# A change to a kernel

A Trainium2 kernel in Tile. Each change is traced through the code before it is run; then its result is given, and at the end why.

## The inputs

From the reference program:

~~~python
kernel_name = 'mk_seq_postln_d1_jaxref_r4_21fde0'
_drawn_inputs = setup_inputs
def setup_inputs(seed: int=0):
    np.random.seed(seed)
    _w = jnp.asarray
    def _L0_attn_setup():
        import jax, jax.numpy as jnp
        import numpy as np
        D_MODEL = 512
        NUM_HEADS = 16
        HEAD_DIM = D_MODEL // NUM_HEADS
        def _rotary(x, head_dim):
            T = x.shape[-2]
            pos = jnp.arange(T, dtype=jnp.float32)[:, None]
            dim = jnp.arange(head_dim // 2, dtype=jnp.float32)[None, :]
            angle = pos * (1.0 / jnp.power(10000.0, 2.0 * dim / head_dim))
            cos = jnp.cos(angle)
            sin = jnp.sin(angle)
            x1 = x[..., :head_dim // 2]
            x2 = x[..., head_dim // 2:]
            return jnp.concatenate([x1 * cos - x2 * sin, x2 * cos + x1 * sin], axis=-1)
        key = jax.random.key(seed)
        ks = jax.random.split(key, 9)
        B, T, D, H, HD = (2, 512, D_MODEL, NUM_HEADS, HEAD_DIM)
        s = 1.0 / np.sqrt(D)
        return {'x': jax.random.normal(ks[0], (B, T, D), jnp.float32), 'Wq': jax.random.normal(ks[1], (D, D), jnp.float32) * s, 'bq': jnp.zeros((D,), jnp.float32), 'Wk': jax.random.normal(ks[2], (D, HD), jnp.float32) * s, 'bk': jnp.zeros((HD,), jnp.float32), 'Wv': jax.random.normal(ks[3], (D, HD), jnp.float32) * s, 'bv': jnp.zeros((HD,), jnp.float32), 'Wo': jax.random.normal(ks[4], (D, D), jnp.float32) * s, 'bo': jnp.zeros((D,), jnp.float32)}
    _L0_attn_in = _L0_attn_setup()
    def _L0_ffn_setup():
        import jax, jax.numpy as jnp
        import numpy as np
        EPS = 1e-08
        def _quantize(w):
            gamma = jnp.mean(jnp.abs(w))
            return jnp.clip(jnp.round(w / (gamma + EPS)), -1.0, 1.0)
        def _bitlinear(x, w):
            return jnp.matmul(x, _quantize(w).T)
        key = jax.random.key(seed)
        k1, k2, k3, k4 = jax.random.split(key, 4)
        d, h = (512, 1408)
        x = jax.random.normal(k1, (4, 512, d), dtype=jnp.float32)
        w1 = jax.random.normal(k2, (h, d), dtype=jnp.float32)
        w2 = jax.random.normal(k3, (h, d), dtype=jnp.float32)
        w3 = jax.random.normal(k4, (d, h), dtype=jnp.float32)
        return {'x': x, 'w1': w1, 'w2': w2, 'w3': w3}
    _L0_ffn_in = _L0_ffn_setup()
    _d = {'L0_attn_x': _L0_attn_in['x'], 'L0_attn_Wq': _L0_attn_in['Wq'], 'L0_attn_bq': _L0_attn_in['bq'], 'L0_attn_Wk': _L0_attn_in['Wk'], 'L0_attn_bk': _L0_attn_in['bk'], 'L0_attn_Wv': _L0_attn_in['Wv'], 'L0_attn_bv': _L0_attn_in['bv'], 'L0_attn_Wo': _L0_attn_in['Wo'], 'L0_attn_bo': _L0_attn_in['bo'], 'L0_ffn_w1': _L0_ffn_in['w1'], 'L0_ffn_w2': _L0_ffn_in['w2'], 'L0_ffn_w3': _L0_ffn_in['w3']}
    _x0 = _d['L0_attn_x']
    _d['L0_attn_x'] = jax.random.normal(jax.random.fold_in(jax.random.key(seed), 1), (4, 512, 512), dtype=_x0.dtype)
    del _x0
    return _d
def setup_inputs(seed=0):
    import zlib
    import numpy as np
    out = dict(_drawn_inputs(seed))
    spreads = {'L0_attn_bq': (0.0, 0.553),
     'L0_attn_bk': (0.0, 0.764),
     'L0_attn_bv': (0.0, 0.1),
     'L0_attn_bo': (0.0, 0.1)}
    factors = {}
    for name, (base, spread) in spreads.items():
        noise = np.random.default_rng([zlib.crc32(name.encode()), seed]).standard_normal(out[name].shape)
        drawn = base * np.exp(spread * noise) if base else spread * noise
        out[name] = jnp.asarray(drawn.astype(out[name].dtype))
    for name, factor in factors.items():
        out[name] = (out[name] * factor).astype(out[name].dtype)
    return out
~~~

## The kernel

This version passes the check below.

~~~python
from contextlib import ExitStack
import concourse.bass as bass
import concourse.tile as tile
from concourse import mybir
from concourse.bass import ts
from concourse.masks import make_identity
from concourse._compat import with_exitstack
F32 = mybir.dt.float32
F32R = mybir.dt.float32r
BF16 = mybir.dt.bfloat16
AF = mybir.ActivationFunctionType
ALU = mybir.AluOpType
AX = mybir.AxisListType
PSUM = bass.MemoryType.PSUM
DRAM = bass.MemoryType.DRAM
P = 128
HD = 32
HALF = HD // 2
LN_EPS = 1e-5
Q_EPS = 1e-8
@with_exitstack
def postln_block(
    ctx: ExitStack,
    tc: tile.TileContext,
    x: bass.AP,
    xT: bass.AP,
    wq: bass.AP,
    bq: bass.AP,
    wkv: bass.AP,
    bkv: bass.AP,
    wo: bass.AP,
    bo: bass.AP,
    wf: bass.AP,
    cos: bass.AP,
    sin: bass.AP,
    out: bass.AP,
):
    nc = tc.nc
    B, T, D = x.shape
    NC = D // P
    NT = T // P
    NF = wf.shape[1]
    NG = P // HD
    SCALE = 1.0 / float(HD) ** 0.5
    W = 512
    const = ctx.enter_context(tc.tile_pool(name="const", bufs=1))
    small = ctx.enter_context(tc.tile_pool(name="small", bufs=2))
    work = ctx.enter_context(tc.tile_pool(name="work", bufs=2))
    xp = ctx.enter_context(tc.tile_pool(name="xp", bufs=9))
    t8 = ctx.enter_context(tc.tile_pool(name="t8", bufs=4))
    hp = ctx.enter_context(tc.tile_pool(name="hp", bufs=15))
    wp = ctx.enter_context(tc.tile_pool(name="wp", bufs=4))
    esp = ctx.enter_context(tc.tile_pool(name="esp", bufs=4))
    dram = ctx.enter_context(tc.tile_pool(name="dram", bufs=1, space=DRAM))
    ps_sc = ctx.enter_context(tc.tile_pool(name="ps_sc", bufs=2, space=PSUM))
    ps_acc = ctx.enter_context(tc.tile_pool(name="ps_acc", bufs=1, space=PSUM))
    ps_mm = ctx.enter_context(tc.tile_pool(name="ps_mm", bufs=2, space=PSUM))
    def mm(out, lhsT, rhs, start, stop):
        tc.keep_in_program_order(nc.tensor.matmul(out, lhsT=lhsT, rhs=rhs, start=start, stop=stop))
    def transpose(out, in_, identity):
        tc.keep_in_program_order(nc.tensor.transpose(out, in_, identity))
    ident = const.tile([P, P], F32, name="ident")
    make_identity(nc, ident)
    ones = const.tile([P, P], F32, name="ones")
    nc.gpsimd.memset(ones, 1.0)
    ones_r = const.tile([P, P], F32R, name="ones_r")
    nc.gpsimd.memset(ones_r.bitcast(F32), 1.0)
    eps_t = const.tile([P, 1], F32, name="eps_t")
    nc.gpsimd.memset(eps_t, LN_EPS)
    wkv_sb = const.tile([P, NC, P], F32, name="wkv_sb")
    wq_sb = const.tile([P, NC, D], F32, name="wq_sb")
    wo_sb = const.tile([P, NC, D], F32, name="wo_sb")
    bq_sb = const.tile([P, NC], F32, name="bq_sb")
    bkv_sb = const.tile([P, 1], F32, name="bkv_sb")
    bo_sb = const.tile([P, D], F32, name="bo_sb")
    cos_sb = const.tile([P, T], F32, name="cos_sb")
    sin_sb = const.tile([P, T], F32, name="sin_sb")
    def load_xT(b):
        t = t8.tile([P, NC, T], F32, tag="t8", name="xT")
        for c in range(NC):
            nc.sync.dma_start(out=t[:, c, :], in_=xT[b, :, c, :])
        return t
    nc.sync.dma_start(out=wkv_sb, in_=wkv.rearrange("(c p) m -> p c m", p=P))
    xTs = {0: load_xT(0)}
    nc.sync.dma_start(out=bkv_sb, in_=bkv)
    nc.sync.dma_start(out=bq_sb, in_=bq)
    nc.sync.dma_start(out=cos_sb, in_=cos)
    nc.sync.dma_start(out=sin_sb, in_=sin)
    for c in range(NC):
        nc.sync.dma_start(out=wq_sb[:, c, :], in_=wq[ts(c, P), :])
    kept = [[dram.tile([P, W], F32R, name=f"w{m}_{f}") for f in range(NF)] for m in range(3)]
    def quantized(m):
        part = small.tile([P, NF], F32, tag="part", name="part")
        raws = []
        for f in range(NF):
            raw = hp.tile([P, W], F32, tag="h", name="raw")
            nc.sync.dma_start(out=raw, in_=wf[m, f])
            junk = small.tile([P, W], BF16, tag="junk", name="junk", bufs=1)
            nc.scalar.activation(junk, raw, AF.Abs, accum_out=part[:, f : f + 1])
            raws.append(raw)
        yield
        row = small.tile([P, 1], F32, tag="row", name="row")
        nc.vector.tensor_reduce(row, part, AX.X, ALU.add)
        pg = ps_mm.tile([P, 1], F32, tag="mm", name="pg")
        mm(pg, ones, row, True, True)
        gamma = small.tile([P, 1], F32, tag="gamma", name="gamma")
        nc.vector.tensor_scalar(gamma, pg, 1.0 / (NF * W * P), Q_EPS, ALU.mult, ALU.add)
        hi = small.tile([P, 1], F32, tag="hi", name="hi")
        lo = small.tile([P, 1], F32, tag="lo", name="lo")
        nc.vector.tensor_scalar(hi, gamma, 0.5, None, ALU.mult)
        nc.vector.tensor_scalar(lo, gamma, -0.5, None, ALU.mult)
        yield
        for f, raw in enumerate(raws):
            neg = small.tile([P, W], BF16, tag="neg", name="neg")
            nc.vector.tensor_scalar(neg, raw, lo, None, ALU.is_lt)
            q = wp.tile([P, W], F32R, tag="q", name="q", bufs=2)
            nc.vector.scalar_tensor_tensor(q, raw, hi, neg, ALU.is_gt, ALU.subtract)
            nc.sync.dma_start(out=kept[m][f].bitcast(F32), in_=q.bitcast(F32))
            if f % 2:
                yield
    swap = [(i + HALF) % HD for i in range(HD)]
    class Batch:
        pass
    def project_in(b, s):
        if b not in xTs:
            xTs[b] = load_xT(b)
        xTb = xTs.pop(b)
        s.kT = work.tile([P, T], F32, tag="kT", name="kT")
        pk = ps_mm.tile([P, T], F32, tag="mm", name="pk")
        for c in range(NC):
            mm(pk, wkv_sb[:, c, :], xTb[:, c, :], c == 0, c == NC - 1)
        kv = work.tile([P, T], F32, tag="rot_a", name="kv")
        sw = work.tile([P, T], F32, tag="rot_b", name="sw")
        nc.scalar.activation(kv, pk, AF.Identity, bias=bkv_sb)
        yield
        n = P - HD
        cs = work.tile([P, T], F32, tag="rot_c", name="cs", bufs=1)
        nc.gpsimd.tensor_tensor(cs[0:n], kv[0:n], cos_sb[0:n], ALU.mult)
        nc.vector.stream_shuffle(sw[0:n], kv[0:n], swap)
        nc.vector.tensor_tensor(sw[0:n], sw[0:n], sin_sb[0:n], ALU.mult)
        nc.vector.tensor_tensor(s.kT[0:n], cs[0:n], sw[0:n], ALU.add)
        nc.vector.tensor_tensor(s.kT[n:P], cs[0:HD], sw[0:HD], ALU.add)
        s.qT = t8.tile([P, NC, T], F32, tag="t8", name="qT")
        s.q_ready = 0
        for c in range(NC):
            pq = ps_mm.tile([P, T], F32, tag="mm", name="pq")
            for d in range(NC):
                mm(pq, wq_sb[:, d, ts(c, P)], xTb[:, d, :], d == 0, d == NC - 1)
            r = work.tile([P, T], F32, tag="rot_a", name="r")
            w = work.tile([P, T], F32, tag="rot_b", name="w")
            nc.scalar.activation(r, pq, AF.Identity, bias=bq_sb[:, c : c + 1])
            nc.vector.stream_shuffle(w, r, swap)
            nc.gpsimd.tensor_tensor(r, r, cos_sb, ALU.mult)
            nc.vector.tensor_tensor(w, w, sin_sb, ALU.mult)
            nc.vector.tensor_tensor(s.qT[:, c, :], r, w, ALU.add)
            if c == 0:
                pv = ps_mm.tile([P, NT, HD], F32, tag="mm", name="pv")
                for t in range(NT):
                    transpose(pv[:, t, :], kv[n:P, ts(t, P)], ident[n:P, n:P])
                s.v = work.tile([P, NT, HD], F32, tag="v", name="v")
                nc.scalar.copy(s.v, pv)
            s.q_ready = c + 1
            yield
    def maxima(s):
        mx = work.tile([P, NC, NG, NT], F32, tag="mx", name="mx")
        s.negm = [None] * NC
        def spread(c):
            pm = ps_mm.tile([NG * NT, P], F32, tag="mm", name="pm")
            transpose(pm, mx[:, c].rearrange("p i t -> p (i t)"), ident)
            mH = small.tile([NG * NT, P], F32R, tag="mH", name="mH")
            mL = small.tile([NG * NT, P], F32R, tag="mL", name="mL")
            nc.scalar.mul(mH, pm, -1.0)
            nc.vector.scalar_tensor_tensor(mL, pm, -1.0, mH.bitcast(F32), ALU.mult, ALU.subtract)
            s.negm[c] = work.tile([P, T], F32R, tag="negm", name="negm", bufs=5)
            for i in range(NG):
                for n, m in enumerate((mH, mL)):
                    nc.sync.dma_start(
                        out=s.negm[c].bitcast(F32)[HD * i + n : HD * i + n + 1, :].rearrange(
                            "o (t k) -> o t k", k=P
                        ),
                        in_=m.bitcast(F32)[ts(i, NT), :],
                    )
        for c in range(NC):
            for t in range(NT):
                assert s.q_ready > c
                for j in range(2):
                    ps = ps_sc.tile([P, 2, T], F32, tag="sc", name="ps")
                    for i in range(2):
                        rows = ts(2 * j + i, HD)
                        mm(ps[:, i, :], s.qT[rows, c, ts(t, P)], s.kT[rows, :], True, True)
                    nc.vector.tensor_reduce(mx[:, c, 2 * j : 2 * j + 2, t], ps, AX.X, ALU.max)
                if t == 1 and c > 0:
                    spread(c - 1)
                yield
        s.spread_last = lambda: spread(NC - 1)
    def attend(s):
        s.ctxT = t8.tile([P, NC, T], F32, tag="t8", name="ctxT")
        acc, den = {}, {}
        def scores(c, t):
            pss = []
            for j in range(2):
                ps = ps_sc.tile([P, 2, T], F32, tag="sc", name="ps")
                pss.append(ps)
                for i in range(2):
                    rows = ts(2 * j + i, HD)
                    mm(ps[:, i, :], s.kT[rows, ts(t, P)], s.qT[rows, c, :], True, False)
            for j, ps in enumerate(pss):
                for i in range(2):
                    rows = slice(HD * (2 * j + i), HD * (2 * j + i) + 2)
                    mm(ps[:, i, :], ones_r[rows, :], s.negm[c][rows, :], False, True)
            es = []
            for ps in pss:
                e = esp.tile([P, 2, T], F32, tag="es", name="es")
                nc.scalar.activation(e, ps, AF.Exp, scale=SCALE)
                es.append(e)
            return es
        def weigh(c, t, es):
            if t == 0:
                acc[c] = ps_acc.tile([P, T], F32, tag="acc", name="acc")
                den[c] = ps_acc.tile([P, T], F32, tag="den", name="den")
            for a, left in ((acc[c], s.v[:, t, :]), (den[c], ones[:, 0:HD])):
                for i in range(NG):
                    mm(a[ts(i, HD), :], left, es[i // 2][:, i % 2, :], t == 0, t == NT - 1)
            if t == NT - 1:
                rden = work.tile([P, T], F32, tag="rden", name="rden")
                nc.scalar.copy(rden, den[c])
                nc.scalar.copy(s.ctxT[:, c, :], acc[c])
                nc.vector.reciprocal(rden, rden)
                nc.vector.tensor_tensor(s.ctxT[:, c, :], s.ctxT[:, c, :], rden, ALU.mult)
        last = None
        for c in range(NC):
            for t in range(NT):
                es = scores(c, t)
                if last is not None:
                    weigh(*last)
                last = (c, t, es)
                yield
        weigh(*last)
        yield
    def layernorm(hs, mv):
        rstd = small.tile([P, NT], F32, tag="rstd", name="rstd")
        nc.scalar.activation(rstd, mv[:, :, 1], AF.Sqrt, bias=eps_t)
        nc.vector.reciprocal(rstd, rstd)
        for t, h in enumerate(hs):
            nc.vector.tensor_scalar(
                h, h, mv[:, t, 0:1], rstd[:, t : t + 1], ALU.subtract, ALU.mult
            )
    def stats(h, mv, t):
        st = small.tile([P, 6], F32, tag="st", name="st", bufs=4)
        nc.vector.bn_stats(st, h)
        nc.vector.bn_aggr(mv[:, t, :], st)
    def project_out(b, s):
        s.x = []
        for t in range(NT):
            xt = xp.tile([P, D], F32, tag="x", name="xt")
            nc.sync.dma_start(out=xt, in_=x[b, ts(t, P), :])
            nc.gpsimd.tensor_tensor(xt, xt, bo_sb, ALU.add)
            s.x.append(xt)
        mv = small.tile([P, NT, 2], F32, tag="mv", name="mv")
        for t in range(NT):
            po = ps_mm.tile([P, D], F32, tag="mm", name="po")
            for c in range(NC):
                mm(po, s.ctxT[:, c, ts(t, P)], wo_sb[:, c, :], c == 0, c == NC - 1)
            nc.vector.tensor_tensor(s.x[t], s.x[t], po, ALU.add)
            stats(s.x[t], mv, t)
            if t == NT - 1:
                layernorm(s.x, mv)
            yield
    def split(head, tail, whole):
        nc.scalar.copy(head, whole)
        nc.vector.tensor_tensor(tail, whole, head.bitcast(F32), ALU.subtract)
    def feed_forward(b, s):
        y = [work.tile([P, NC, T], F32R, tag=f"y{i}", name=f"y{i}", bufs=1) for i in range(2)]
        for t in range(NT):
            pt = ps_mm.tile([P, NC, P], F32, tag="mm", name="pt")
            for c in range(NC):
                transpose(pt[:, c, :], s.x[t][:, ts(c, P)], ident)
            split(y[0][:, :, ts(t, P)], y[1][:, :, ts(t, P)], pt)
            yield
        mv = small.tile([P, NT, 2], F32, tag="mv2", name="mv2")
        half = (NF + 1) // 2
        for fs in (range(half), range(half, NF)):
            h = []
            for f in fs:
                ps = []
                for m in range(2):
                    w = wp.tile([P, NC, P], F32R, tag="wg", name="wg")
                    nc.sync.dma_start(
                        out=w.bitcast(F32).rearrange("p c m -> p (c m)"),
                        in_=kept[m][f].bitcast(F32),
                    )
                    g = ps_mm.tile([P, T], F32, tag="mm", name="gu")
                    for c in range(NC):
                        for i, part in enumerate(y):
                            mm(g, w[:, c, :], part[:, c, :], c == 0 and i == 0, c == NC - 1 and i == 1)
                    ps.append(g)
                    if m == 0:
                        th = work.tile([P, T], F32, tag="th", name="th")
                        nc.scalar.activation(th, g, AF.Tanh, scale=0.5)
                        yield
                hw = work.tile([P, T], F32, tag="hw", name="hw")
                nc.vector.scalar_tensor_tensor(hw, th, 1.0, ps[1], ALU.add, ALU.mult)
                parts = [hp.tile([P, T], F32R, tag="h", name=f"h{i}") for i in range(2)]
                split(*parts, hw)
                h.append(parts)
                yield
            w3 = []
            for f in fs:
                w = wp.tile([P, W], F32R, tag="wd", name="wd", bufs=7)
                nc.sync.dma_start(out=w.bitcast(F32), in_=kept[2][f].bitcast(F32))
                w3.append(w)
            for t in range(NT):
                po = ps_mm.tile([P, D], F32, tag="mm", name="po")
                for n, w in enumerate(w3):
                    for i in range(2):
                        mm(
                            po,
                            h[n][i][:, ts(t, P)],
                            w,
                            n == 0 and i == 0,
                            n == len(w3) - 1 and i == 1,
                        )
                nc.vector.scalar_tensor_tensor(s.x[t], po, 0.5, s.x[t], ALU.mult, ALU.add)
                if fs[0]:
                    stats(s.x[t], mv, t)
                    if t == NT - 1:
                        layernorm(s.x, mv)
                        for u in range(NT):
                            nc.sync.dma_start(out=out[b, ts(u, P), :], in_=s.x[u])
                yield
    def chain(*gens):
        for g in gens:
            yield from g
    def take(gen, n=1):
        for _ in range(n):
            next(gen, None)
    batches = [Batch() for _ in range(B)]
    weights = chain(*(quantized(m) for m in range(3)))
    first = project_in(0, batches[0])
    take(first, 3)
    take(weights)
    nc.sync.dma_start(out=wo_sb, in_=wo.rearrange("(c p) m -> p c m", p=P))
    nc.sync.dma_start(out=bo_sb, in_=bo.partition_broadcast(P))
    fill = chain(first, project_in(1, batches[1]))
    for b in range(B):
        s = batches[b]
        for n, _ in enumerate(maxima(s)):
            take(fill)
            if b == 0 and n > 3:
                take(weights)
        take(fill)
        s.spread_last()
        take(fill, 2)
        for _ in attend(s):
            take(fill)
            take(weights)
        take(fill)
        for _ in project_out(b, s):
            take(fill)
        if b + 1 < B:
            fill = chain(
                fill,
                *([project_in(b + 2, batches[b + 2])] if b + 2 < B else []),
                feed_forward(b, s),
            )
    for _ in chain(fill, feed_forward(B - 1, batches[B - 1])):
        pass
def kernel(
    L0_attn_x, L0_attn_Wq, L0_attn_bq, L0_attn_Wk, L0_attn_bk, L0_attn_Wv, L0_attn_bv,
    L0_attn_Wo, L0_attn_bo, L0_ffn_w1, L0_ffn_w2, L0_ffn_w3,
):
    import numpy as np
    import concourse.bacc as bacc
    from concourse.bass_utils import run_bass_kernel_spmd
    f32 = np.float32
    B, T, D = L0_attn_x.shape
    F = L0_ffn_w1.shape[0]
    NC, NF = D // P, F // P
    pos = np.arange(T, dtype=f32)[:, None]
    dim = np.arange(HALF, dtype=f32)[None, :]
    angle = pos * (f32(1.0) / np.power(f32(10000.0), f32(2.0) * dim / f32(HD)))
    c, s = np.cos(angle).T, np.sin(angle).T
    cos = np.tile(np.concatenate([c, c]), (P // HD, 1))
    sin = np.tile(np.concatenate([-s, s]), (P // HD, 1))
    def tiles(w):
        return np.asarray(w).reshape(NF, P, NC, P).transpose(0, 3, 2, 1).reshape(NF, P, D)
    wk, wv = np.asarray(L0_attn_Wk), np.asarray(L0_attn_Wv)
    bk, bv = np.asarray(L0_attn_bk), np.asarray(L0_attn_bv)
    ins = {
        "x": L0_attn_x,
        "xT": np.asarray(L0_attn_x).reshape(B, T, NC, P).transpose(0, 3, 2, 1),
        "wq": L0_attn_Wq,
        "bq": np.asarray(L0_attn_bq).reshape(-1, P).T,
        "wkv": np.concatenate([wk, wk, wk, wv], axis=1),
        "bkv": np.concatenate([bk, bk, bk, bv])[:, None],
        "wo": L0_attn_Wo,
        "bo": L0_attn_bo,
        "wf": np.stack(
            [tiles(L0_ffn_w1), tiles(L0_ffn_w2), np.asarray(L0_ffn_w3).T.reshape(NF, P, D)]
        ),
        "cos": cos,
        "sin": sin,
    }
    nc = bacc.Bacc("TRN2", target_bir_lowering=False, num_devices=1)
    arrays, args = {}, []
    for name, a in ins.items():
        a = np.ascontiguousarray(a)
        arrays[f"in_{name}"] = a
        args.append(
            nc.dram_tensor(f"in_{name}", a.shape, mybir.dt.from_np(a.dtype), kind="ExternalInput").ap()
        )
    args.append(nc.dram_tensor("out_0", L0_attn_x.shape, F32, kind="ExternalOutput").ap())
    with tile.TileContext(nc) as tc:
        postln_block(tc, *args)
    r = run_bass_kernel_spmd(nc, [arrays], core_ids=[0])
    return r.results[0]["out_0"]
~~~

## The check

Each version is built for the chip and then run in the instruction-level simulator with its race detector on. The run must end, and the outputs must be finite and agree with the reference within bounds. A version can fail by a data race, a semaphore race, a deadlock, NaN or inf, wrong values, a read of memory that it has not written, or a refusal by the build. The simulator fills memory that was never written with NaN and refuses most reads of bytes that still belong to an earlier tile. Tile gives a tile its slot at its first write; tiles of one tag take their slots in the order in which the code first writes them, while other ready work may be reordered; a deadlock over slots is found when the kernel is built.

## Change 1, to the kernel above

~~~diff
--- before.py
+++ after.py
@@ -46,15 +46,14 @@
     const = ctx.enter_context(tc.tile_pool(name="const", bufs=1))
     small = ctx.enter_context(tc.tile_pool(name="small", bufs=2))
     work = ctx.enter_context(tc.tile_pool(name="work", bufs=2))
-    xp = ctx.enter_context(tc.tile_pool(name="xp", bufs=9))
-    t8 = ctx.enter_context(tc.tile_pool(name="t8", bufs=4))
-    hp = ctx.enter_context(tc.tile_pool(name="hp", bufs=15))
+    xp = ctx.enter_context(tc.tile_pool(name="xp", bufs=8))
+    hp = ctx.enter_context(tc.tile_pool(name="hp", bufs=14))
     wp = ctx.enter_context(tc.tile_pool(name="wp", bufs=4))
-    esp = ctx.enter_context(tc.tile_pool(name="esp", bufs=4))
+    esp = ctx.enter_context(tc.tile_pool(name="esp", bufs=6))
     dram = ctx.enter_context(tc.tile_pool(name="dram", bufs=1, space=DRAM))
     ps_sc = ctx.enter_context(tc.tile_pool(name="ps_sc", bufs=2, space=PSUM))
     ps_acc = ctx.enter_context(tc.tile_pool(name="ps_acc", bufs=1, space=PSUM))
-    ps_mm = ctx.enter_context(tc.tile_pool(name="ps_mm", bufs=2, space=PSUM))
+    ps_mm = ctx.enter_context(tc.tile_pool(name="ps_mm", bufs=3, space=PSUM))
     def mm(out, lhsT, rhs, start, stop):
         tc.keep_in_program_order(nc.tensor.matmul(out, lhsT=lhsT, rhs=rhs, start=start, stop=stop))
     def transpose(out, in_, identity):
@@ -75,13 +74,15 @@
     bo_sb = const.tile([P, D], F32, name="bo_sb")
     cos_sb = const.tile([P, T], F32, name="cos_sb")
     sin_sb = const.tile([P, T], F32, name="sin_sb")
+    class Batch:
+        pass
+    batches = [Batch() for _ in range(B)]
     def load_xT(b):
-        t = t8.tile([P, NC, T], F32, tag="t8", name="xT")
+        batches[b].xT = work.tile([P, NC, T], F32, tag="xT", name="xT", bufs=1)
         for c in range(NC):
-            nc.sync.dma_start(out=t[:, c, :], in_=xT[b, :, c, :])
-        return t
+            nc.sync.dma_start(out=batches[b].xT[:, c, :], in_=xT[b, :, c, :])
     nc.sync.dma_start(out=wkv_sb, in_=wkv.rearrange("(c p) m -> p c m", p=P))
-    xTs = {0: load_xT(0)}
+    load_xT(0)
     nc.sync.dma_start(out=bkv_sb, in_=bkv)
     nc.sync.dma_start(out=bq_sb, in_=bq)
     nc.sync.dma_start(out=cos_sb, in_=cos)
@@ -109,50 +110,54 @@
         lo = small.tile([P, 1], F32, tag="lo", name="lo")
         nc.vector.tensor_scalar(hi, gamma, 0.5, None, ALU.mult)
         nc.vector.tensor_scalar(lo, gamma, -0.5, None, ALU.mult)
-        yield
         for f, raw in enumerate(raws):
+            if f % 2 == 0:
+                yield
             neg = small.tile([P, W], BF16, tag="neg", name="neg")
-            nc.vector.tensor_scalar(neg, raw, lo, None, ALU.is_lt)
-            q = wp.tile([P, W], F32R, tag="q", name="q", bufs=2)
+            (nc.gpsimd if m < 2 else nc.vector).tensor_scalar(neg, raw, lo, None, ALU.is_lt)
+            q = wp.tile([P, W], F32R, tag="wg", name="q")
             nc.vector.scalar_tensor_tensor(q, raw, hi, neg, ALU.is_gt, ALU.subtract)
             nc.sync.dma_start(out=kept[m][f].bitcast(F32), in_=q.bitcast(F32))
-            if f % 2:
-                yield
     swap = [(i + HALF) % HD for i in range(HD)]
-    class Batch:
-        pass
-    def project_in(b, s):
-        if b not in xTs:
-            xTs[b] = load_xT(b)
-        xTb = xTs.pop(b)
-        s.kT = work.tile([P, T], F32, tag="kT", name="kT")
+    def rotated(outs, src, bias, r, n, pool):
+        w = work.tile([P, T], F32, tag="rot_b", name="w")
+        a = work.tile([P, T], F32, tag="rot_c", name="a", bufs=1)
+        if pool:
+            nc.gpsimd.tensor_tensor(a[0:n], r[0:n], cos_sb[0:n], ALU.mult)
+        else:
+            nc.vector.scalar_tensor_tensor(a[0:n], src[0:n], bias[0:n], cos_sb[0:n], ALU.add, ALU.mult)
+        nc.vector.stream_shuffle(w[0:n], r[0:n], swap)
+        nc.vector.tensor_tensor(w[0:n], w[0:n], sin_sb[0:n], ALU.mult)
+        for out, rows in outs:
+            nc.vector.tensor_tensor(out, a[rows], w[rows], ALU.add)
+    def project_in(b):
+        s = batches[b]
+        n = P - HD
         pk = ps_mm.tile([P, T], F32, tag="mm", name="pk")
         for c in range(NC):
-            mm(pk, wkv_sb[:, c, :], xTb[:, c, :], c == 0, c == NC - 1)
+            mm(pk, wkv_sb[:, c, :], s.xT[:, c, :], c == 0, c == NC - 1)
+            if c == 1:
+                yield 1.8
         kv = work.tile([P, T], F32, tag="rot_a", name="kv")
-        sw = work.tile([P, T], F32, tag="rot_b", name="sw")
         nc.scalar.activation(kv, pk, AF.Identity, bias=bkv_sb)
-        yield
-        n = P - HD
-        cs = work.tile([P, T], F32, tag="rot_c", name="cs", bufs=1)
-        nc.gpsimd.tensor_tensor(cs[0:n], kv[0:n], cos_sb[0:n], ALU.mult)
-        nc.vector.stream_shuffle(sw[0:n], kv[0:n], swap)
-        nc.vector.tensor_tensor(sw[0:n], sw[0:n], sin_sb[0:n], ALU.mult)
-        nc.vector.tensor_tensor(s.kT[0:n], cs[0:n], sw[0:n], ALU.add)
-        nc.vector.tensor_tensor(s.kT[n:P], cs[0:HD], sw[0:HD], ALU.add)
-        s.qT = t8.tile([P, NC, T], F32, tag="t8", name="qT")
+        s.kT = work.tile([P, T], F32, tag="kT", name="kT")
+        rotated(
+            [(s.kT[0:n], slice(0, n)), (s.kT[n:P], slice(0, HD))], pk, bkv_sb, kv, n, b == 0
+        )
+        yield 1.8
+        s.qT = work.tile([P, NC, T], F32, tag="qT", name="qT")
         s.q_ready = 0
         for c in range(NC):
             pq = ps_mm.tile([P, T], F32, tag="mm", name="pq")
             for d in range(NC):
-                mm(pq, wq_sb[:, d, ts(c, P)], xTb[:, d, :], d == 0, d == NC - 1)
+                mm(pq, wq_sb[:, d, ts(c, P)], s.xT[:, d, :], d == 0, d == NC - 1)
+                if d == 1:
+                    yield 1.8
             r = work.tile([P, T], F32, tag="rot_a", name="r")
-            w = work.tile([P, T], F32, tag="rot_b", name="w")
             nc.scalar.activation(r, pq, AF.Identity, bias=bq_sb[:, c : c + 1])
-            nc.vector.stream_shuffle(w, r, swap)
-            nc.gpsimd.tensor_tensor(r, r, cos_sb, ALU.mult)
-            nc.vector.tensor_tensor(w, w, sin_sb, ALU.mult)
-            nc.vector.tensor_tensor(s.qT[:, c, :], r, w, ALU.add)
+            rotated(
+                [(s.qT[:, c, :], slice(0, P))], pq, bq_sb[:, c : c + 1], r, P, b == 0
+            )
             if c == 0:
                 pv = ps_mm.tile([P, NT, HD], F32, tag="mm", name="pv")
                 for t in range(NT):
@@ -160,83 +165,90 @@
                 s.v = work.tile([P, NT, HD], F32, tag="v", name="v")
                 nc.scalar.copy(s.v, pv)
             s.q_ready = c + 1
-            yield
-    def maxima(s):
-        mx = work.tile([P, NC, NG, NT], F32, tag="mx", name="mx")
-        s.negm = [None] * NC
-        def spread(c):
-            pm = ps_mm.tile([NG * NT, P], F32, tag="mm", name="pm")
-            transpose(pm, mx[:, c].rearrange("p i t -> p (i t)"), ident)
-            mH = small.tile([NG * NT, P], F32R, tag="mH", name="mH")
-            mL = small.tile([NG * NT, P], F32R, tag="mL", name="mL")
-            nc.scalar.mul(mH, pm, -1.0)
-            nc.vector.scalar_tensor_tensor(mL, pm, -1.0, mH.bitcast(F32), ALU.mult, ALU.subtract)
-            s.negm[c] = work.tile([P, T], F32R, tag="negm", name="negm", bufs=5)
+            yield 1.8
+        if b + 1 < B:
+            load_xT(b + 1)
+    def maxima(b, c, t):
+        s = batches[b]
+        assert s.q_ready > c
+        if t == 0:
+            s.mx = small.tile([P, NG, NT], F32, tag="mx", name="mx")
+        for j in range(2):
+            ps = ps_sc.tile([P, 2, T], F32, tag="sc", name="ps")
+            for i in range(2):
+                rows = ts(2 * j + i, HD)
+                mm(ps[:, i, :], s.qT[rows, c, ts(t, P)], s.kT[rows, :], True, True)
+            nc.vector.tensor_reduce(s.mx[:, 2 * j : 2 * j + 2, t], ps, AX.X, ALU.max)
+    def spread(b, c):
+        s = batches[b]
+        pm = ps_mm.tile([NG * NT, P], F32, tag="mm", name="pm")
+        transpose(pm, s.mx.rearrange("p i t -> p (i t)"), ident)
+        mH = small.tile([NG * NT, P], F32R, tag="mH", name="mH")
+        mL = small.tile([NG * NT, P], F32R, tag="mL", name="mL")
+        nc.scalar.mul(mH, pm, -1.0)
+        nc.vector.scalar_tensor_tensor(mL, pm, -1.0, mH.bitcast(F32), ALU.mult, ALU.subtract)
+        s.negm[c] = work.tile([P, T], F32R, tag="negm", name="negm", bufs=3)
+        for n, m in enumerate((mH, mL)):
             for i in range(NG):
-                for n, m in enumerate((mH, mL)):
-                    nc.sync.dma_start(
-                        out=s.negm[c].bitcast(F32)[HD * i + n : HD * i + n + 1, :].rearrange(
-                            "o (t k) -> o t k", k=P
-                        ),
-                        in_=m.bitcast(F32)[ts(i, NT), :],
-                    )
-        for c in range(NC):
-            for t in range(NT):
-                assert s.q_ready > c
+                nc.sync.dma_start(
+                    out=s.negm[c].bitcast(F32)[HD * i + n : HD * i + n + 1, :].rearrange(
+                        "o (t k) -> o t k", k=P
+                    ),
+                    in_=m.bitcast(F32)[ts(i, NT), :],
+                )
+    def scores(b, c, t):
+        s = batches[b]
+        pss = []
+        for j in range(2):
+            ps = ps_sc.tile([P, 2, T], F32, tag="sc", name="ps")
+            pss.append(ps)
+            for i in range(2):
+                rows = ts(2 * j + i, HD)
+                mm(ps[:, i, :], s.kT[rows, ts(t, P)], s.qT[rows, c, :], True, False)
+        for j, ps in enumerate(pss):
+            for i in range(2):
+                rows = slice(HD * (2 * j + i), HD * (2 * j + i) + 2)
+                mm(ps[:, i, :], ones_r[rows, :], s.negm[c][rows, :], False, True)
+        es = []
+        for j, ps in enumerate(pss):
+            e = esp.tile([P, 2, T], F32, tag="es", name="es")
+            nc.scalar.activation(e, ps, AF.Exp, scale=SCALE)
+            es.append(e)
+        if b > 0:
+            if t == 0:
+                s.first = es
+            elif t == 1:
+                s.total = [work.tile([P, 2, T], F32, tag=f"total{j}", name="total", bufs=1) for j in range(2)]
                 for j in range(2):
-                    ps = ps_sc.tile([P, 2, T], F32, tag="sc", name="ps")
-                    for i in range(2):
-                        rows = ts(2 * j + i, HD)
-                        mm(ps[:, i, :], s.qT[rows, c, ts(t, P)], s.kT[rows, :], True, True)
-                    nc.vector.tensor_reduce(mx[:, c, 2 * j : 2 * j + 2, t], ps, AX.X, ALU.max)
-                if t == 1 and c > 0:
-                    spread(c - 1)
-                yield
-        s.spread_last = lambda: spread(NC - 1)
-    def attend(s):
-        s.ctxT = t8.tile([P, NC, T], F32, tag="t8", name="ctxT")
-        acc, den = {}, {}
-        def scores(c, t):
-            pss = []
-            for j in range(2):
-                ps = ps_sc.tile([P, 2, T], F32, tag="sc", name="ps")
-                pss.append(ps)
-                for i in range(2):
-                    rows = ts(2 * j + i, HD)
-                    mm(ps[:, i, :], s.kT[rows, ts(t, P)], s.qT[rows, c, :], True, False)
-            for j, ps in enumerate(pss):
-                for i in range(2):
-                    rows = slice(HD * (2 * j + i), HD * (2 * j + i) + 2)
-                    mm(ps[:, i, :], ones_r[rows, :], s.negm[c][rows, :], False, True)
-            es = []
-            for ps in pss:
-                e = esp.tile([P, 2, T], F32, tag="es", name="es")
-                nc.scalar.activation(e, ps, AF.Exp, scale=SCALE)
-                es.append(e)
-            return es
-        def weigh(c, t, es):
+                    nc.gpsimd.tensor_tensor(s.total[j], s.first[j], es[j], ALU.add)
+            else:
+                for j in range(2):
+                    nc.gpsimd.tensor_tensor(s.total[j], s.total[j], es[j], ALU.add)
+        return es
+    def columns(out, left, right, start, stop):
+        for i in range(NG):
+            mm(out[ts(i, HD), :], left, right[i // 2][:, i % 2, :], start, stop)
+    def weigh(b, c, t, es):
+        s = batches[b]
+        if t == 0:
+            s.acc = ps_acc.tile([P, T], F32, tag="acc", name="acc")
+            if c == 0:
+                s.ctxT = work.tile([P, NC, T], F32, tag="ctxT", name="ctxT", bufs=1)
+        columns(s.acc, s.v[:, t, :], es, t == 0, t == NT - 1)
+        if b == 0:
             if t == 0:
-                acc[c] = ps_acc.tile([P, T], F32, tag="acc", name="acc")
-                den[c] = ps_acc.tile([P, T], F32, tag="den", name="den")
-            for a, left in ((acc[c], s.v[:, t, :]), (den[c], ones[:, 0:HD])):
-                for i in range(NG):
-                    mm(a[ts(i, HD), :], left, es[i // 2][:, i % 2, :], t == 0, t == NT - 1)
-            if t == NT - 1:
-                rden = work.tile([P, T], F32, tag="rden", name="rden")
-                nc.scalar.copy(rden, den[c])
-                nc.scalar.copy(s.ctxT[:, c, :], acc[c])
-                nc.vector.reciprocal(rden, rden)
-                nc.vector.tensor_tensor(s.ctxT[:, c, :], s.ctxT[:, c, :], rden, ALU.mult)
-        last = None
-        for c in range(NC):
-            for t in range(NT):
-                es = scores(c, t)
-                if last is not None:
-                    weigh(*last)
-                last = (c, t, es)
-                yield
-        weigh(*last)
-        yield
+                s.den = ps_mm.tile([P, T], F32, tag="mm", name="den")
+            columns(s.den, ones[:, 0:HD], es, t == 0, t == NT - 1)
+        if t == NT - 1:
+            nc.scalar.copy(s.ctxT[:, c, :], s.acc)
+    def normalize(b, c):
+        s = batches[b]
+        if b > 0:
+            s.den = ps_mm.tile([P, T], F32, tag="mm", name="den")
+            columns(s.den, ones[:, 0:HD], s.total, True, True)
+        rden = work.tile([P, T], F32, tag="rden", name="rden", bufs=1)
+        nc.vector.reciprocal(rden, s.den)
+        nc.vector.tensor_tensor(s.ctxT[:, c, :], s.ctxT[:, c, :], rden, ALU.mult)
     def layernorm(hs, mv):
         rstd = small.tile([P, NT], F32, tag="rstd", name="rstd")
         nc.scalar.activation(rstd, mv[:, :, 1], AF.Sqrt, bias=eps_t)
@@ -249,34 +261,39 @@
         st = small.tile([P, 6], F32, tag="st", name="st", bufs=4)
         nc.vector.bn_stats(st, h)
         nc.vector.bn_aggr(mv[:, t, :], st)
-    def project_out(b, s):
-        s.x = []
+    def load_x(b):
+        batches[b].x = []
         for t in range(NT):
             xt = xp.tile([P, D], F32, tag="x", name="xt")
             nc.sync.dma_start(out=xt, in_=x[b, ts(t, P), :])
             nc.gpsimd.tensor_tensor(xt, xt, bo_sb, ALU.add)
-            s.x.append(xt)
+            batches[b].x.append(xt)
+    def project_out(b):
+        s = batches[b]
         mv = small.tile([P, NT, 2], F32, tag="mv", name="mv")
         for t in range(NT):
             po = ps_mm.tile([P, D], F32, tag="mm", name="po")
             for c in range(NC):
                 mm(po, s.ctxT[:, c, ts(t, P)], wo_sb[:, c, :], c == 0, c == NC - 1)
+                if c == 1:
+                    yield 1.8
             nc.vector.tensor_tensor(s.x[t], s.x[t], po, ALU.add)
             stats(s.x[t], mv, t)
             if t == NT - 1:
                 layernorm(s.x, mv)
-            yield
+            yield 1.8
     def split(head, tail, whole):
         nc.scalar.copy(head, whole)
         nc.vector.tensor_tensor(tail, whole, head.bitcast(F32), ALU.subtract)
-    def feed_forward(b, s):
+    def feed_forward(b):
+        s = batches[b]
         y = [work.tile([P, NC, T], F32R, tag=f"y{i}", name=f"y{i}", bufs=1) for i in range(2)]
         for t in range(NT):
             pt = ps_mm.tile([P, NC, P], F32, tag="mm", name="pt")
             for c in range(NC):
                 transpose(pt[:, c, :], s.x[t][:, ts(c, P)], ident)
             split(y[0][:, :, ts(t, P)], y[1][:, :, ts(t, P)], pt)
-            yield
+            yield 0.9
         mv = small.tile([P, NT, 2], F32, tag="mv2", name="mv2")
         half = (NF + 1) // 2
         for fs in (range(half), range(half, NF)):
@@ -297,16 +314,16 @@
                     if m == 0:
                         th = work.tile([P, T], F32, tag="th", name="th")
                         nc.scalar.activation(th, g, AF.Tanh, scale=0.5)
-                        yield
+                        yield 1.9
                 hw = work.tile([P, T], F32, tag="hw", name="hw")
                 nc.vector.scalar_tensor_tensor(hw, th, 1.0, ps[1], ALU.add, ALU.mult)
                 parts = [hp.tile([P, T], F32R, tag="h", name=f"h{i}") for i in range(2)]
                 split(*parts, hw)
                 h.append(parts)
-                yield
+                yield 1.9
             w3 = []
             for f in fs:
-                w = wp.tile([P, W], F32R, tag="wd", name="wd", bufs=7)
+                w = wp.tile([P, W], F32R, tag="wd", name="wd", bufs=6)
                 nc.sync.dma_start(out=w.bitcast(F32), in_=kept[2][f].bitcast(F32))
                 w3.append(w)
             for t in range(NT):
@@ -327,43 +344,97 @@
                         layernorm(s.x, mv)
                         for u in range(NT):
                             nc.sync.dma_start(out=out[b, ts(u, P), :], in_=s.x[u])
-                yield
+                yield 0.24 * 2 * len(w3)
     def chain(*gens):
         for g in gens:
             yield from g
-    def take(gen, n=1):
+    class Fill:
+        def __init__(self):
+            self.gens, self.due = [], 0.0
+        def add(self, *gens):
+            self.gens.extend(gens)
+        def one(self):
+            while self.gens:
+                length = next(self.gens[0], None)
+                if length is not None:
+                    return length
+                self.gens.pop(0)
+            return None
+        def draw(self, us):
+            self.due += us
+            while self.due > 0.9:
+                length = self.one()
+                if length is None:
+                    self.due = 0.0
+                    break
+                self.due -= length
+    weights = chain(*(quantized(m) for m in range(3)))
+    def quantize(n=1):
         for _ in range(n):
-            next(gen, None)
-    batches = [Batch() for _ in range(B)]
-    weights = chain(*(quantized(m) for m in range(3)))
-    first = project_in(0, batches[0])
-    take(first, 3)
-    take(weights)
+            next(weights, None)
+    for s in batches:
+        s.negm = [None] * NC
+    steps = [(b, c, t) for b in range(B) for c in range(NC) for t in range(NT)]
+    LEAD = 6
+    PER = NC * NT
+    fill = Fill()
+    fill.add(project_in(0))
+    while not getattr(batches[0], "q_ready", 0):
+        fill.one()
+    quantize()
     nc.sync.dma_start(out=wo_sb, in_=wo.rearrange("(c p) m -> p c m", p=P))
     nc.sync.dma_start(out=bo_sb, in_=bo.partition_broadcast(P))
-    fill = chain(first, project_in(1, batches[1]))
-    for b in range(B):
-        s = batches[b]
-        for n, _ in enumerate(maxima(s)):
-            take(fill)
-            if b == 0 and n > 3:
-                take(weights)
-        take(fill)
-        s.spread_last()
-        take(fill, 2)
-        for _ in attend(s):
-            take(fill)
-            take(weights)
-        take(fill)
-        for _ in project_out(b, s):
-            take(fill)
-        if b + 1 < B:
-            fill = chain(
-                fill,
-                *([project_in(b + 2, batches[b + 2])] if b + 2 < B else []),
-                feed_forward(b, s),
-            )
-    for _ in chain(fill, feed_forward(B - 1, batches[B - 1])):
+    fill.add(project_in(1))
+    def find_maxima(n):
+        if n >= len(steps):
+            return
+        b, c, t = steps[n]
+        while batches[b].q_ready <= c:
+            fill.one()
+        maxima(*steps[n])
+    for n in range(LEAD):
+        find_maxima(n)
+        fill.draw(1.8)
+        if n == NT:
+            spread(*steps[n - 1][:2])
+    last = None
+    late = []
+    for n, (b, c, t) in enumerate(steps):
+        if n % PER == 0:
+            pace = 1.8 if b == 0 else (5.8 if b + 1 < B else 4.2)
+        es = scores(b, c, t)
+        if last is not None:
+            weigh(*last)
+        last = (b, c, t, es)
+        for when, do in list(late):
+            if n >= when:
+                do()
+                late.remove((when, do))
+        if t == NT - 1:
+            wait = 1 if b == 0 else 2
+            late.append((n + wait, lambda b=b, c=c: normalize(b, c)))
+            if c == NC - 1:
+                late.append((n + wait + 1, lambda b=b: (
+                    fill.gens.insert(0, project_out(b)), fill.add(feed_forward(b)))))
+        if c == NC // 2 and t == 0:
+            load_x(b)
+        fill.draw(0.4 * pace)
+        find_maxima(n + LEAD)
+        quantize()
+        fill.draw(0.6 * pace)
+        m = n + LEAD
+        if m % NT == 0 and m < len(steps) + 1:
+            spread(*steps[m - 1][:2])
+        if c == 0 and t == 0 and 0 < b < B - 1:
+            fill.gens.insert(0, project_in(b + 1))
+    weigh(*last)
+    fill.draw(4.0)
+    fill.draw(4.0)
+    for when, do in late:
+        if do is not None:
+            fill.draw(4.0)
+            do()
+    while fill.one() is not None:
         pass
 def kernel(
     L0_attn_x, L0_attn_Wq, L0_attn_bq, L0_attn_Wk, L0_attn_bk, L0_attn_Wv, L0_attn_bv,
~~~

### Trace

1. Hunks in order.
- Pools: `xp` 9→8, `t8` removed, `hp` 15→14, `esp` 4→6, `ps_mm` 2→3.
- `load_xT` stores `batches[b].xT`, tag "xT", bufs=1.
- `quantized`: `neg` on GpSimd for m<2; `q` joins tag "wg"; yields moved.
- `rotated` and `project_in`: for b>0 VectorE reads the projection from PSUM; yields carry lengths and also fall inside accumulations; `qT` has bufs=2.
- `maxima` becomes one step per call, with `s.mx` as [P, NG, NT], tag "mx" in `small` (bufs=2). `spread` reads `s.mx`; `negm` has bufs=3.
- `scores`/`weigh`/`normalize`: `total0`/`total1` (bufs=1), `den` in tag "mm", `ctxT` bufs=1.
- - `load_x` is taken out of `project_out`; `project_out` and `feed_forward` get weighted yields; `wd` 7→6.
- Driver: `Fill`, `LEAD = 6`, `late`, one loop over 64 steps.

2. PSUM space. `ps_sc` is 2 tiles of 4 KiB = 4 banks, `acc` is 1, `ps_mm` is 3. The total is 8 banks of 2 KiB, the number the Trainium skill's PSUM page gives. It fits.

3. SBUF space, bytes per partition.
- const 26208; small 5952; xp 16384; hp 28672; wp 8192+12288=20480; esp 24576.
- work: xT 8192, rot_a 4096, rot_b 4096, rot_c 2048, kT 4096, qT 16384, v 1024, negm 6144, totals 8192, ctxT 8192, rden 2048, y 16384, th 4096, hw 4096 = 89088.
- The sum is 211360. The Trainium skill's SBUF page leaves about 208 KiB = 212992, and the same sum for the earlier kernel is 211744. Space closes.

4. New operands. `scalar_tensor_tensor(a[0:n], src[0:n], bias[0:n], cos_sb[0:n], ALU.add, ALU.mult)` has one PSUM tensor, one SBUF tensor and a pointer scalar, all starting at partition 0. The PSUM page allows VectorE one PSUM tensor input. The GpSimd additions (`neg` from `raw`, `total` from `es`) touch SBUF only. Legal.

5. Could tag "mm" (3 slots) jam the in-order PE stream? For batch 0, `den` opens at n=1, 5, 9, 13 in `weigh` and closes in `normalize` at n=4, 8, 12, 16. Beside it, one suspended `pq` and one short `pm` may be open: 3. Later, a suspended `project_in(3)` under `project_out(1)` gives 2, and `pm` or `den` makes 3. `feed_forward` holds no open bank across its yields. Closed.

6. Is `batches[2].xT` there when `project_in(2)` starts? It is inserted at the end of n=16. Work owed to `project_in(0)` and `project_in(1)` after startup is 6 and 10 yields of 1.8, or 28.8 µs. The draws give 10.8 + 28.8 = 39.6 µs by the end of n=15, and running off the end of `project_in(1)` calls `load_xT(2)`. `qT(0)` was last read at n=15 and `v(0)` at n=16. Closed.

7. Maxima, by hand. Writer: `if t == 0: s.mx = small.tile([P, NG, NT], ...)`, then `tensor_reduce(s.mx[:, 2 * j : 2 * j + 2, t], ...)`. Reader: `transpose(pm, s.mx.rearrange("p i t -> p (i t)"), ident)`, all 16 columns.
The lead-in loop runs `find_maxima(n)`, then `fill.draw(1.8)`, then `if n == NT: spread(*steps[n - 1][:2])`.
- n=0: steps[0]=(0,0,0) creates tile A and writes t=0.
- n=1, 2, 3: t=1, 2, 3 of A. A is complete.
- n=4: `find_maxima(4)` is maxima(0,1,0). Since t==0, `s.mx` is rebound to tile B and only B's t=0 columns (4 of 16) are written. In the same trip `spread(0, 0)` runs.

Does `spread(0, 0)` read A? It takes `s = batches[b]` and reads `s.mx`; no per-c copy exists, so the name now means B. The earlier code indexed `mx[:, c]`, which survived the next c; this one does not.

8. What does B hold? Tag "mx" has bufs=2; A took one slot and B takes the other at its first write, with nothing before it there. B's t=1 columns come from `find_maxima(5)`, traced after the transpose; t=2 and t=3 come from steps 6 and 7, at n=0 and n=1 of the main loop. Dependencies follow traced order, so those writes wait for the transpose instead of feeding it. The transpose therefore reads 12 of 16 columns that nothing has written, on every schedule. In the simulator they are NaN. They would reach `nc.scalar.mul(mH, pm, -1.0)` through `pm`.

9. Does the main loop repeat it? Trip n=2: `find_maxima(8)` is (0,2,0), which rebinds to tile C in A's slot; then m=8, `m % NT == 0`, and `spread(0, 1)` reads C with only t=0 written, where the rest still belongs to A. The same happens at n=6. At n=10, m=16, `find_maxima(16)` touches batches[1], so `batches[0].mx` is intact and `spread(0, 3)` is right. So three of four groups per batch are hit.

10. `total` and `late`. For b>0 the normalization is due at the t=3 step plus 2. With (1,0,3) at n=19 it is due at n=21, steps[21]=(1,1,1). That trip calls `scores` first, which does `s.total = [...]` for c=1, t==1; then `late` runs `normalize(1, 0)`, whose `columns(s.den, ones[:, 0:HD], s.total, True, True)` sums the c=1 tile over two key blocks. The denominator is wrong: finite, but much later than step 8. For c=3 the next trips belong to the next batch's object, so the right tile is read, and the new batch's total waits for that PE read, which does not depend on it. No cycle.

11. Other places. `negm` with 3 slots: negm[0] is last read at n=3 and negm[3] is spread at n=10; fine. `es` holds 6: at t=1 `first`, the present pair and one spare pair; fine. `x` with 8 slots: two batches of 4, with `load_x(b)` at c==2. `load_x(2)` at n=40 needs batch 0's four back, which needs `feed_forward(0)` to end; about 99 µs is queued from n=17 plus 18 for `project_in(3)` and 14.4 for `project_out(1)`, against 5.8 per trip, so it ends near n=40. Even if it trails, the waiting loads feed only `project_out(2)`, queued behind `feed_forward(0)`'s remainder only from n=50. Closed.

12. Weighing. Two faults are certain: the rebinding of `s.mx` before `spread`, met in the lead-in, and the rebinding of `s.total` before `normalize`, met in batch 1. The first comes first. It is a read of columns never written, and at n=2 of bytes of an earlier tile. It could be reported as the NaN it yields. The forecast is a failing run by that read, with NaN as the nearest alternative.

Verdict before the run: it reads memory that it has not written, or goes out of bounds (chance of passing: 2 in 100).

### Result

The version deadlocked.

~~~text
DeadlockException: Deadlock detected!
Tile xt_4020 (needed by I-4021, InstDMACopy from kernel.py::268) is waiting for a slot of tag 'x' of pool 'xp' (bufs=8); all of that tag's slots are held by xt_1759, xt_1762, xt_1765, xt_1768, xt_2908, xt_2911, xt_2914, xt_2917.
Tile wd_4408 (needed by I-4409, InstDMACopy from kernel.py::327) is waiting for a slot of tag 'wd' (without tag= or offset=, a tile's tag is its name) of pool 'wp' (bufs=6); all of that tag's slots are held by wd_3839, wd_3841, wd_3843, wd_3845, wd_3847, wd_4406.
Tile wg_4181 (needed by I-4182, InstDMACopy from kernel.py::305) is waiting for a slot of tag 'wg' (without tag= or offset=, a tile's tag is its name) of pool 'wp' (bufs=4); all of that tag's slots are held by wg_4062, wg_4106, wg_4131, wg_4164.
Tile ctxT_3606 (needed by I-3769, InstTensorCopy from kernel.py::243) is waiting for a slot of tag 'ctxT' (without tag= or offset=, a tile's tag is its name) of pool 'work' (bufs=1); all of that tag's slots are held by ctxT_2482.
Tile acc_3805 (needed by I-3806, InstMatmult from kernel.py::58) is waiting for a slot of tag 'acc' (without tag= or offset=, a tile's tag is its name) of pool 'ps_acc' (bufs=1); all of that tag's slots are held by acc_3605.
If the tiles on a line above must be live at the same time, raise bufs= for their tag or give some of them another tag.
  line 484, in kernel: with tile.TileContext(nc) as tc:
~~~

## Trying a fix

`acc_3805` waits for `acc_3605`, whose reader I-3769 (`nc.scalar.copy` into `ctxT_3606`) waits for `ctxT_2482`, batch 2's. That tile is held until the last matmuls of `project_out(2)`. These are eight pieces of 1.8, 14.4 in all, inserted at n=50; batch 3's pace is 4.2, so n=50 to 52 draw 12.6. By the numbering, the last piece falls after I-3806 (n=53) in the ordered PE stream: a cycle through `ctxT` with bufs=1. `project_out` can finish a trip earlier; a second `ctxT` slot costs 8192 bytes and does not fit. Inserting it after `normalize` in the same trip suffices, except for batch 0, where `project_in(2)` would overtake it. Steps 8 to 10 name two hidden faults, mended too: tiles kept per `c`.

~~~diff
--- before.py
+++ after.py
@@ -173,5 +173,5 @@
         assert s.q_ready > c
         if t == 0:
-            s.mx = small.tile([P, NG, NT], F32, tag="mx", name="mx")
+            s.mx = s.mxs[c] = small.tile([P, NG, NT], F32, tag="mx", name="mx")
         for j in range(2):
             ps = ps_sc.tile([P, 2, T], F32, tag="sc", name="ps")
@@ -183,5 +183,5 @@
         s = batches[b]
         pm = ps_mm.tile([NG * NT, P], F32, tag="mm", name="pm")
-        transpose(pm, s.mx.rearrange("p i t -> p (i t)"), ident)
+        transpose(pm, s.mxs[c].rearrange("p i t -> p (i t)"), ident)
         mH = small.tile([NG * NT, P], F32R, tag="mH", name="mH")
         mL = small.tile([NG * NT, P], F32R, tag="mL", name="mL")
@@ -219,5 +219,5 @@
                 s.first = es
             elif t == 1:
-                s.total = [work.tile([P, 2, T], F32, tag=f"total{j}", name="total", bufs=1) for j in range(2)]
+                s.total = s.totals[c] = [work.tile([P, 2, T], F32, tag=f"total{j}", name="total", bufs=1) for j in range(2)]
                 for j in range(2):
                     nc.gpsimd.tensor_tensor(s.total[j], s.first[j], es[j], ALU.add)
@@ -246,5 +246,5 @@
         if b > 0:
             s.den = ps_mm.tile([P, T], F32, tag="mm", name="den")
-            columns(s.den, ones[:, 0:HD], s.total, True, True)
+            columns(s.den, ones[:, 0:HD], s.totals[c], True, True)
         rden = work.tile([P, T], F32, tag="rden", name="rden", bufs=1)
         nc.vector.reciprocal(rden, s.den)
@@ -375,4 +375,6 @@
     for s in batches:
         s.negm = [None] * NC
+        s.mxs = [None] * NC
+        s.totals = [None] * NC
     steps = [(b, c, t) for b in range(B) for c in range(NC) for t in range(NT)]
     LEAD = 6
@@ -415,5 +417,5 @@
             late.append((n + wait, lambda b=b, c=c: normalize(b, c)))
             if c == NC - 1:
-                late.append((n + wait + 1, lambda b=b: (
+                late.append((n + wait + (b == 0), lambda b=b: (
                     fill.gens.insert(0, project_out(b)), fill.add(feed_forward(b)))))
         if c == NC // 2 and t == 0:
~~~

From n=49 to n=52 the draws give 16.8; a debt of at most 1.98 and the 0.9 threshold leave at least 13.92, above the 12.6 of seven pieces, so the eighth precedes `weigh` at n=53. `spread` and `normalize` now read the tiles of their own `c`. New totals wait for the denominator matmuls, which need only the old totals, and `es` has 6 slots. Space is unchanged. The risk is a further slot cycle in the stretch after n=53, which the build never reached. Chance of passing: 83 in 100.

The patched version passed the check.

The run confirms that the build now finds an order and that the values agree; the patched version was not run on a chip. It cures the cycle and gives up the trip between `normalize` and `project_out` for later batches. The per-`c` tiles were not tested alone. "which the build never reached" is false: `wd_4406`, numbered far beyond I-3806, already held a slot. A loop like the one in `find_maxima` could guard `ctxT` without counting.

## Why change 1 failed

`tc.keep_in_program_order` fixes the order of the PE stream as traced. So the last matmuls that read a tile must be traced before any matmul that can start only after that tile's slot is rewritten; with bufs=1 the next tile of the tag does that. The rule comes from that call and the slot list in the message. Before the change, the driver ran `project_out` to its end before the next `attend`, so the readers always came first.

On a chip. The build stops while the instructions are being ordered, so no program exists and nothing reaches a chip.

The trace in hindsight. No step visited `s.ctxT = work.tile([P, NC, T], F32, tag="ctxT", name="ctxT", bufs=1)` across a batch boundary. Step 5 asked about a jam of the ordered PE stream but counted only tag "mm". Step 10 closed with "No cycle" after looking at `total` alone. Step 11 reckoned with 5.8 per trip, which holds up to the n=40 it asked about, but never set the last batch's 4.2 against the 14.4 that it had itself given for `project_out`. It also said that `project_out(2)` would be queued behind the remainder of `feed_forward(0)`, which is false: `fill.gens.insert(0, project_out(b))` puts it in front of whatever is still queued.

Steps 7 to 9 describe a real slip in the code: `spread` reads the rebound `s.mx`. Step 10's rebinding of `s.total` before `normalize` is also real. Neither showed in a run, since the build stopped first and the patched version mends both together with the cycle. Step 12 ranked them by run time, although a slot deadlock is found while building.

To carry over. When a tile with bufs=1 is rewritten per batch while its last readers come from a paced generator, compare the work drawn before the next in-order matmul that needs the rewrite with the generator's length, at every pace, the last batch's included.
